# A change to a kernel

A Trainium2 kernel in raw Bass. Each change is traced through the code before it is run; then its result is given, and at the end why.

## The inputs

From the reference program:

~~~python
kernel_name = 'mk_lm_tower_d1_tok_ids256_r4_0626ef'
~~~

The reference program's inputs, by name, type and shape:

~~~text
x: int32 [8, 256]
L0_tok_emb: float32 [50257, 64]
L0_tok_W: float32 [64, 64, 9]
L0_tok_b: float32 [64]
L0_attn_W_ih_0: float32 [256, 64]
L0_attn_W_hh_0: float32 [256, 256]
L0_attn_b_ih_0: float32 [256]
L0_attn_b_hh_0: float32 [256]
L0_attn_W_ih_1: float32 [256, 256]
L0_attn_W_hh_1: float32 [256, 256]
L0_attn_b_ih_1: float32 [256]
L0_attn_b_hh_1: float32 [256]
L0_attn_fc_w: float32 [64, 256]
L0_attn_fc_b: float32 [64]
L0_ffn_router_w: float32 [8, 64]
L0_ffn_w1: float32 [8, 64, 64]
L0_ffn_b1: float32 [8, 64]
L0_ffn_w2: float32 [8, 64, 64]
L0_ffn_b2: float32 [8, 64]
~~~

## The kernel

This version passes the check below. Lines that stand in the diff are not repeated here, as marked.

~~~python
import concourse.bass as bass
from concourse import mybir
from contextlib import ExitStack
F32 = mybir.dt.float32
BF16 = mybir.dt.bfloat16
I32 = mybir.dt.int32
U32 = mybir.dt.uint32
ALU = mybir.AluOpType
ACT = mybir.ActivationFunctionType
AX = mybir.AxisListType
BATCH, TIME = 8, 256
VOCAB, D, TAPS = 50257, 64, 9
HID = 256
EXPERTS = 8
HALO = TAPS // 2
PAD = 2 * HALO
STEPS = 16
# ... lines 18 to 24 stand in the diff
FT = (WIN + 127) // 128
PAIRS = EXPERTS // 2
EPS = 1e-5
def hi(ap):
    return ap.bitcast(BF16)[..., 1::2]
def build(nc, ids, table, conv_w, conv_b, wih0, whh0, bih0, bhh0, wih1, whh1, bih1, bhh1,
          fc_w, fc_b, router, w1, b1, w2, b2, ident, sel, expert_no, out):
    out_v = out.rearrange("b t d -> t b d")
    with ExitStack() as ctx:
        def sb(name, shape, dt=F32):
            return ctx.enter_context(nc.sbuf_tensor(name, shape, dt))
        def bank(name):
            return ctx.enter_context(nc.psum_tensor(name, [128, 512], F32))
# ... lines 38 to 45 stand in the diff
        conv_sb = sb("conv_sb", [128, FT, D])
        fc_sb = sb("fc_sb", [128, KT, D])
        conv_bias = sb("conv_bias", [D, 1])
        fc_bias = sb("fc_bias", [D, 1])
        router_sb = sb("router_sb", [D, EXPERTS])
        w1_sb = sb("w1_sb", [D + 1, EXPERTS * D])
        w2_sb = sb("w2_sb", [128, PAIRS, D])
        b2_sb = sb("b2_sb", [EXPERTS, D])
        id_sb = sb("id_sb", [128, 128])
        sel_f = sb("sel_f", [PARTS * EXPERTS, PAIRS * 128])
        sel_sb = sb("sel_sb", [PARTS * EXPERTS, PAIRS * 128], BF16)
        eno_sb = sb("eno_sb", [128, EXPERTS])
        ones = sb("ones", [1, SUB * BATCH], BF16)
        half_neg = sb("half_neg", [128, 1])
        warm = sb("warm", [1, 1])
        ids_sb = sb("ids_sb", [TOK, TILES], I32)
        start_f = sb("start_f", [TOK, TILES])
        start_row = sb("start_row", [TOK, TILES], U32)
        row_now = sb("row_now", [TOK, 1], U32)
        window = sb("window", [TOK, WIN])
        winT = sb("winT", [128, FT, TOK])
        convT = sb("convT", [D, TOK])
        h_now = sb("h_now", [TOK, D])
        h_all = sb("h_all", [TOK, TILES * D])
# ... lines 70 to 76 stand in the diff
        h2 = sb("h2", [TOK, D])
        xn2 = sb("xn2", [TOK, D + 1])
        x2T = sb("x2T", [D + 1, TOK])
        hx = sb("hx", [TOK, D])
# ... lines 81 to 87 stand in the diff
        c1 = sb("c1", [TOK, EXPERTS])
        c2 = sb("c2", [TOK, EXPERTS])
        comb = sb("comb", [TOK, PARTS, EXPERTS])
        combT = sb("combT", [PARTS * EXPERTS, TOK])
        act = sb("act", [128, PAIRS, TOK])
        actc = sb("actc", [128, PAIRS, TOK])
        yT = sb("yT", [D, TOK])
        o_sb = sb("o_sb", [TOK, D])
        pre = [[bank(f"pre{l}{j}") for j in range(2)] for l in range(2)]
        bank_t, bank_a, bank_f, bank_u = bank("bank_t"), bank("bank_a"), bank("bank_f"), bank("bank_u")
        pre_v = [[p[:, 0:KT * SUB * 24].rearrange("p (m s c) -> p m s c", m=KT, s=SUB) for p in pl] for pl in pre]
        winT_ps = bank_t[:, :].rearrange("p (f t) -> p f t", t=TOK)
        cb_ps = winT_ps
        win4_ps, convT_ps = bank_a[0:64, 0:128], bank_a[0:D, 128:256]
        h_ps, xT_ps = bank_a[:, 256:256 + D], bank_a[0:D + 1, 320:448]
        fcT_ps, h2_ps, x2T_ps = bank_f[0:D, 0:128], bank_f[:, 128:128 + D], bank_f[0:D + 1, 192:320]
        logit_ps, combT_ps = bank_f[:, 320:328], bank_f[0:24, 336:464]
        u_ps = bank_u[:, :].rearrange("p (e t) -> p e t", t=TOK)
        yT_ps, y_ps = bank_u[0:D, 0:128], bank_u[:, 128:128 + D]
        ld_ids, ld_rnn0, ld_rnn1, ld_conv, ld_moe, ld_misc, ld_bias = (
            sem(n) for n in ("ld_ids", "ld_rnn0", "ld_rnn1", "ld_conv", "ld_moe", "ld_misc", "ld_bias"))
        init_done, split0, split1, split_own, moe_ready, starts_ready = (
            sem(n) for n in ("init_done", "split0", "split1", "split_own", "moe_ready", "starts_ready"))
        prod_done = [sem("prod_done0"), sem("prod_done1")]
        sum_done = [sem("sum_done0"), sem("sum_done1")]
        tanh_done = [sem("tanh_done0"), sem("tanh_done1")]
# ... lines 114 to 127 stand in the diff
        block = ctx.enter_context(nc.Block())
        FULL = dict(gather=True, l0=True, l1_old=True, l1_new=True, a=True, f1=True, f2=True)
        def only(**k):
            return {**dict.fromkeys(FULL, False), **k}
        FIRST = [(-1, only(a=True, gather=True)), (0, only(l0=True, l1_new=True, a=True, gather=True)),
                 (1, {**FULL, "f2": False}), (2, FULL)]
        LAST = [(TILES - 2, {**FULL, "gather": False}), (TILES - 1, {**FULL, "a": False, "gather": False}), (TILES, only(l1_old=True, f1=True, f2=True)),
                (TILES + 1, only(f2=True))]
        LOOP = (3, TILES - 2)
        def periods(eng, body):
            for i, has in FIRST:
                body(i, has)
            with eng.Fori(*LOOP) as i:
                body(i, FULL)
            for i, has in LAST:
                body(i, has)
        def reach(eng, semaphore, value):
            if isinstance(value, int) and value <= 0:
                return
            eng.wait_ge(semaphore, value)
        def waits_apart(eng, *waits):
            eng.wait_ge(init_done, 6)
            for semaphore, value in waits:
                reach(eng, semaphore, value)
        def l1_here(has, s):
            return has["l1_old"] if s < LAG else has["l1_new"]
        @block.sync
# ... lines 155 to 166 stand in the diff
            sp.dma_start(bias1[0:1, 0, :], bih1).then_inc(ld_rnn1, 16)
            sp.dma_start(b1_tmp[:], bhh1).then_inc(ld_rnn1, 16)
            sp.dma_start(w1_sb[0:D, :], w1).then_inc(ld_moe, 16)
            sp.dma_start(w1_sb[D:D + 1, :], b1).then_inc(ld_moe, 16)
            sp.dma_start(w2_sb[:], w2.rearrange("(g p) d -> p g d", p=128)).then_inc(ld_moe, 16)
            sp.dma_start(b2_sb[:], b2).then_inc(ld_moe, 16)
            sp.dma_start(router_sb[:], router).then_inc(ld_moe, 16)
            sp.dma_start(sel_f[:], sel).then_inc(ld_moe, 16)
            sp.dma_start(eno_sb[:], expert_no).then_inc(ld_moe, 16)
            def store(t):
                sp.wait_ge(o_done, t + 1)
                sp.dma_start(out_v[bass.ds(t * STEPS, STEPS), :, :], o_sb[:]).then_inc(stored, 16)
            with sp.Fori(0, TILES) as t:
                store(t)
            sp.wait_ge(stored, 16 * TILES)
        @block.gpsimd
        def _(pool):
            nc.gpsimd.memset(half_neg[:], -0.5).then_inc(init_done, 1)
            nc.gpsimd.memset(xn[:, D:D + 1], 1.0).then_inc(init_done, 1)
            nc.gpsimd.memset(xn2[:, D:D + 1], 1.0).then_inc(init_done, 1)
            pool.wait_ge(init_done, 6)
            pool.wait_ge(starts_ready, 1)
            def gather(t):
                reach(pool, win_t, t)
                reach(pool, gathered, 16 * t)
                nc.gpsimd.tensor_copy(row_now[:], start_row[:, bass.ds(t, 1)])
                pool.drain()
                pool.indirect_dma_start(out=window[:, :], out_offset=None, in_=table,
                                        in_offset=bass.IndirectOffsetOnAxis(ap=row_now[:, 0:1], axis=0)
# ... lines 196 to 203 stand in the diff
                    reach(pool, rw_done, t)
                    nc.gpsimd.tensor_tensor(gap[:, 0:1], top[:, 0:1], top[:, 1:2], ALU.subtract)
                    nc.gpsimd.tensor_tensor(gap[:, 1:2], top[:, 1:2], top[:, 0:1], ALU.subtract).then_inc(gap_done, 1)
                    waits_apart(pool, (topi_done, t + 1), (rw_done, t + 1))
                    nc.gpsimd.tensor_scalar(share[:], rw[:], 0.5, 0.5, ALU.mult, ALU.add).then_inc(share_done, 1)
                    waits_apart(pool, (share_done, t + 1))
                    nc.gpsimd.tensor_scalar(c1[:], eno_sb[:], top_f[:, 0:1], share[:, 0:1], ALU.is_equal, ALU.mult)
                    nc.gpsimd.tensor_scalar(c2[:], eno_sb[:], top_f[:, 1:2], share[:, 1:2], ALU.is_equal, ALU.mult).then_inc(c12, 1)
# ... lines 212 to 217 stand in the diff
                    nc.gpsimd.tensor_copy(h_all[:, bass.ds(t * D, D)], h_now[:]).then_inc(h_saved, 1)
                    waits_apart(pool, (st1, t + 1))
                    nc.gpsimd.tensor_scalar(ve1[:], mv1[:, 1:2], EPS, None, ALU.add).then_inc(var1, 1)
                    pool.wait_ge(var1, t + 1)
                    nc.gpsimd.tensor_tensor(rs1[:], ve1[:], half_neg[:], ALU.pow).then_inc(rs1_done, 1)
                    waits_apart(pool, (xT_t, t), (rs1_done, t + 1))
                    nc.gpsimd.tensor_scalar(xn[:, 0:D], h_now[:], mv1[:, 0:1], rs1[:], ALU.subtract, ALU.mult).then_inc(xn_done, 1)
                if has["f1"]:
                    t = i - 1
                    waits_apart(pool, (st2, t + 1))
                    nc.gpsimd.tensor_scalar(ve2[:], mv2[:, 1:2], EPS, None, ALU.add).then_inc(var2, 1)
                    pool.wait_ge(var2, t + 1)
                    nc.gpsimd.tensor_tensor(rs2[:], ve2[:], half_neg[:], ALU.pow).then_inc(rs2_done, 1)
                    waits_apart(pool, (x2T_t, t), (rs2_done, t + 1))
                    nc.gpsimd.tensor_scalar(xn2[:, 0:D], h2[:], mv2[:, 0:1], rs2[:], ALU.subtract, ALU.mult).then_inc(xn2_done, 1)
                    pool.wait_ge(xn2_done, t + 1)
                    reach(pool, o_done, t)
                    nc.gpsimd.tensor_tensor(hx[:], h2[:], xn2[:, 0:D], ALU.add).then_inc(hx_done, 1)
            periods(pool, body)
        @block.scalar
        def _(ac):
            ac.dma_start(conv_sb[:, 0:FT - 1, :], conv_w[0:(FT - 1) * 128, :].rearrange("(f p) d -> p f d", p=128)).then_inc(ld_conv, 16)
            ac.dma_start(conv_sb[0:WIN - (FT - 1) * 128, FT - 1, :], conv_w[(FT - 1) * 128:WIN, :]).then_inc(ld_conv, 16)
            ac.dma_start(fc_sb[:], fc_w.rearrange("(k p) d -> p k d", p=128)).then_inc(ld_conv, 16)
            ac.dma_start(conv_bias[:], conv_b).then_inc(ld_misc, 16)
            ac.dma_start(fc_bias[:], fc_b).then_inc(ld_misc, 16)
            ac.wait_ge(init_done, 6)
            nc.scalar.activation(warm[:], half_neg[0:1, :], ACT.Gelu)
            ac.wait_ge(ld_misc, 32)
            def tanh(l, i, s, slot):
                ac.wait_ge(sum_done[l], 16 * i + (s + 1 - LAG * l))
                nc.scalar.activation(hid[l][:, slot, :, 0, :], z[l][:], ACT.Tanh).then_inc(tanh_done[l], 1)
            def filler(i, has, s, b):
# ... lines 251 to 295 stand in the diff
                for s in range(STEPS):
                    if has["l0"]:
                        tanh(0, i, s, s)
                    filler(i, has, s, 0)
                    if l1_here(has, s):
                        tanh(1, i, s, (s - LAG) % STEPS)
                    filler(i, has, s, 1)
            periods(ac, body)
        @block.vector
        def _(dve):
            for l in range(2):
                nc.vector.memset(hid[l][:, STEPS - 1], 0.0).then_inc(init_done, 1)
            nc.vector.memset(ones[:], 1.0).then_inc(init_done, 1)
            dve.wait_ge(ld_ids, 16)
            nc.vector.tensor_scalar(start_f[:], ids_sb[:], float(-HALO), float(VOCAB - 1 + HALO), ALU.max, ALU.min).then_inc(split_own, 1)
            dve.wait_ge(split_own, 1)
            nc.vector.tensor_scalar(start_row[:], start_f[:], float(PAD - HALO), None, ALU.add).then_inc(starts_ready, 1)
            own = [1]
            def split(w, done):
                for p in (1, 2):
                    ins = nc.vector.tensor_tensor(w[:, p, :], w[:, p - 1, :], hi(w[:, p - 1, :]), ALU.subtract)
                    if p == 1:
                        own[0] += 1
                        ins.then_inc(split_own, 1)
# ... lines 320 to 329 stand in the diff
                dve.wait_ge(ld_rnn1, 64)
                nc.vector.tensor_tensor(bias1[:, 0, :], bias1[:, 0, :], b1_tmp[:], ALU.add).then_inc(split_own, 1)
# ... lines 332 to 338 stand in the diff
            def count(l, i, s):
                return 16 * i + (s + 1 - LAG * l)
            def add_groups(l, i, s, slot):
                dve.wait_ge(prod_done[l], count(l, i, s))
# ... lines 343 to 412 stand in the diff
                        nc.vector.tensor_tensor(o_sb[:], y_ps, hx[:], ALU.add).then_inc(o_done, 1)
            def body(i, has):
                for s in range(STEPS):
# ... lines 416 to 429 stand in the diff
        @block.tensor
        def _(pe):
            mm = nc.tensor.matmul
            pe.wait_ge(init_done, 6)
            pe.wait_ge(ld_conv, 64)
            def recurrent(l, i, s, slot):
                reach(pe, state_ready[l], 16 * i + (s - LAG * l))
                prev = (slot - 1) % STEPS
                for k in range(KT):
                    moving = hi(hid[l][:, prev, k].rearrange("p c b -> p (c b)"))
                    for m in range(KT):
                        for p in range(PARTS):
                            w = hi(whh_sb[l][:, p, k * HID + m * 128:k * HID + m * 128 + 128])
                            last = mm(pre_v[l][slot // SUB][:, m, slot % SUB, :], w, moving,
# ... lines 444 to 463 stand in the diff
                              hid[1][:, j * SUB:(j + 1) * SUB, k, 0, :],
# ... lines 465 to 559 stand in the diff
                for s in range(STEPS):
                    if has["l0"]:
                        recurrent(0, i, s, s)
                    filler(i, has, s, 0)
                    if l1_here(has, s):
                        recurrent(1, i, s, (s - LAG) % STEPS)
                    filler(i, has, s, 1)
            periods(pe, body)
_NAMES = ["ids", "table", "conv_w", "conv_b", "wih0", "whh0", "bih0", "bhh0", "wih1", "whh1", "bih1", "bhh1",
          "fc_w", "fc_b", "router", "w1", "b1", "w2", "b2", "ident", "sel", "expert_no"]
def kernel(**inputs):
    import numpy as np
    import concourse.bacc as bacc
    from concourse.bass_utils import run_bass_kernel_spmd
    v = {k: np.asarray(a) for k, a in inputs.items()}
    emb = v["L0_tok_emb"]
    selector = np.zeros((PARTS, EXPERTS, PAIRS, 2, D), np.float32)
    for e in range(EXPERTS):
        selector[:, e, e // 2, e % 2, :] = 1.0
    a = {
        "ids": v["x"].T.reshape(TILES, TOK).T,
        "table": np.concatenate([np.repeat(emb[:1], PAD, 0), emb, np.repeat(emb[-1:], PAD, 0)]),
        "conv_w": v["L0_tok_W"].transpose(2, 1, 0).reshape(WIN, D),
        "conv_b": v["L0_tok_b"].reshape(D, 1),
        "wih0": v["L0_attn_W_ih_0"].T, "whh0": v["L0_attn_W_hh_0"].T,
        "bih0": v["L0_attn_b_ih_0"].reshape(1, HID), "bhh0": v["L0_attn_b_hh_0"].reshape(1, HID),
        "wih1": v["L0_attn_W_ih_1"].T, "whh1": v["L0_attn_W_hh_1"].T,
        "bih1": v["L0_attn_b_ih_1"].reshape(1, HID), "bhh1": v["L0_attn_b_hh_1"].reshape(1, HID),
        "fc_w": v["L0_attn_fc_w"].T, "fc_b": v["L0_attn_fc_b"].reshape(D, 1),
        "router": v["L0_ffn_router_w"].T,
        "w1": v["L0_ffn_w1"].transpose(1, 0, 2).reshape(D, EXPERTS * D), "b1": v["L0_ffn_b1"].reshape(1, EXPERTS * D),
        "w2": v["L0_ffn_w2"].reshape(EXPERTS * D, D), "b2": v["L0_ffn_b2"],
        "ident": np.eye(128, dtype=np.float32),
        "sel": selector.reshape(PARTS * EXPERTS, PAIRS * 128),
        "expert_no": np.tile(np.arange(EXPERTS, dtype=np.float32), (TOK, 1)),
    }
    nc = bacc.Bacc("TRN2", target_bir_lowering=False, num_devices=1)
    arrays, args = {}, []
    for name in _NAMES:
        x = np.ascontiguousarray(a[name])
        arrays[f"in_{name}"] = x
        args.append(nc.dram_tensor(f"in_{name}", x.shape, mybir.dt.from_np(x.dtype), kind="ExternalInput").ap())
    out = nc.dram_tensor("out", (BATCH, TIME, D), F32, kind="ExternalOutput").ap()
    build(nc, *args, out)
    r = run_bass_kernel_spmd(nc, [arrays], core_ids=[0])
    return r.results[0]["out"]
~~~

## The check

Each version is built for the chip and then run in the instruction-level simulator with its race detector on. The run must end, and the outputs must be finite and agree with the reference within bounds. A version can fail by a data race, a semaphore race, a deadlock, NaN or inf, wrong values, a read of memory that it has not written, or a refusal by the build. The simulator fills memory that was never written with NaN and refuses most reads of bytes that still belong to an earlier tile.

## Change 1, to the kernel above

~~~diff
--- before.py
+++ after.py
@@ -18,7 +18,7 @@
 TOK = STEPS * BATCH
 TILES = TIME // STEPS
 SUB = 8
-LAG = SUB + 1
+LAG = SUB + 2
 PARTS = 3
 KT = HID // 128
 WIN = TAPS * D
@@ -38,8 +38,8 @@
         def sem(name):
             return ctx.enter_context(nc.semaphore(name))
         whh_sb = [sb(f"whh{l}", [128, PARTS, KT * HID]) for l in range(2)]
-        wih1_sb = sb("wih1_sb", [128, PARTS, KT * HID])
-        wih0_sb = sb("wih0_sb", [D + 1, PARTS, HID])
+        wih1_sb = sb("wih1_sb", [128, KT * HID])
+        wih0_sb = sb("wih0_sb", [D + 1, HID])
         bias1 = sb("bias1", [1, PARTS, HID])
         b_tmp = sb("b_tmp", [D + 1, HID])
         b1_tmp = sb("b1_tmp", [1, HID])
@@ -70,7 +70,7 @@
         stats1, mv1, ve1, rs1 = sb("stats1", [TOK, 6]), sb("mv1", [TOK, 2]), sb("ve1", [TOK, 1]), sb("rs1", [TOK, 1])
         stats2, mv2, ve2, rs2 = sb("stats2", [TOK, 6]), sb("mv2", [TOK, 2]), sb("ve2", [TOK, 1]), sb("rs2", [TOK, 1])
         xn = sb("xn", [TOK, D + 1])
-        xT = sb("xT", [D + 1, STEPS, PARTS, BATCH])
+        xT = sb("xT", [D + 1, STEPS * BATCH])
         hid = [sb(f"hid{l}", [128, STEPS, KT, PARTS, BATCH]) for l in range(2)]
         z = [sb(f"z{l}", [128, KT, BATCH]) for l in range(2)]
         fcT = sb("fcT", [D, TOK])
@@ -81,7 +81,6 @@
         top = sb("top", [TOK, 8])
         top_i = sb("top_i", [TOK, 8], U32)
         top_f = sb("top_f", [TOK, 2])
-        logit = sb("logit", [TOK, EXPERTS])
         gap = sb("gap", [TOK, 2])
         rw = sb("rw", [TOK, 2])
         share = sb("share", [TOK, 2])
@@ -114,14 +113,14 @@
         rest_done = [sem("rest_done0"), sem("rest_done1")]
         state_ready = [sem("state_ready0"), sem("state_ready1")]
         (gathered, win_t, win_sb, conv_done, conv_sb_done, h_t, h_sb, st1a, st1, var1, rs1_done, xn_done,
-         xT_t, xT_sb, xT_rest, xT_done) = (sem(n) for n in (
+         xT_t, xT_sb) = (sem(n) for n in (
              "gathered", "win_t", "win_sb", "conv_done", "conv_sb_done", "h_t", "h_sb", "st1a", "st1", "var1",
-             "rs1_done", "xn_done", "xT_t", "xT_sb", "xT_rest", "xT_done"))
+             "rs1_done", "xn_done", "xT_t", "xT_sb"))
         (fc_done, fc_sb_done, h2_t, h2_done, st2a, st2, var2, rs2_done, xn2_done, x2T_t, x2T_sb, logit_done, hx_done,
-         logit_sb, top_done, topi_done, gap_done, rw_done, c12, comb_hi, comb_rest, comb_done, combT_t, combT_sb,
+         top_done, topi_done, gap_done, rw_done, c12, comb_hi, comb_rest, comb_done, combT_t, combT_sb,
          u_done, cb_done, index_done, act_done, actc_done, y_done, yT_sb, y_t, o_done, stored) = (sem(n) for n in (
              "fc_done", "fc_sb_done", "h2_t", "h2_done", "st2a", "st2", "var2", "rs2_done", "xn2_done", "x2T_t", "x2T_sb",
-             "logit_done", "hx_done", "logit_sb", "top_done", "topi_done", "gap_done", "rw_done", "c12", "comb_hi",
+             "logit_done", "hx_done", "top_done", "topi_done", "gap_done", "rw_done", "c12", "comb_hi",
              "comb_rest", "comb_done", "combT_t", "combT_sb", "u_done", "cb_done", "index_done", "act_done", "actc_done",
              "y_done", "yT_sb", "y_t", "o_done", "stored"))
         h_saved, share_done = sem("h_saved"), sem("share_done")
@@ -155,12 +154,12 @@
         def _(sp):
             sp.dma_start(ids_sb[:], ids).then_inc(ld_ids, 16)
             sp.dma_start(id_sb[:], ident).then_inc(ld_conv, 16)
-            sp.dma_start(wih0_sb[0:D, 0, :], wih0).then_inc(ld_bias, 16)
-            sp.dma_start(wih0_sb[D:D + 1, 0, :], bih0).then_inc(ld_bias, 16)
+            sp.dma_start(wih0_sb[0:D, :], wih0).then_inc(ld_bias, 16)
+            sp.dma_start(wih0_sb[D:D + 1, :], bih0).then_inc(ld_bias, 16)
             sp.dma_start(b_tmp[D:D + 1, :], bhh0).then_inc(ld_bias, 16)
             sp.dma_start(whh_sb[0][:, 0, :].rearrange("p (k m) -> p k m", k=KT),
                          whh0.rearrange("(k p) m -> p k m", p=128)).then_inc(ld_rnn0, 16)
-            sp.dma_start(wih1_sb[:, 0, :].rearrange("p (k m) -> p k m", k=KT),
+            sp.dma_start(wih1_sb[:].rearrange("p (k m) -> p k m", k=KT),
                          wih1.rearrange("(k p) m -> p k m", p=128)).then_inc(ld_rnn1, 16)
             sp.dma_start(whh_sb[1][:, 0, :].rearrange("p (k m) -> p k m", k=KT),
                          whh1.rearrange("(k p) m -> p k m", p=128)).then_inc(ld_rnn1, 16)
@@ -196,8 +195,6 @@
                                         ).then_inc(gathered, 16)
             gather(0)
             def body(i, has):
-                if has["gather"]:
-                    gather(i + 2)
                 if has["f2"]:
                     t = i - 2
                     pool.wait_ge(top_done, t + 1)
@@ -212,6 +209,8 @@
                     pool.wait_ge(c12, t + 1)
                     reach(pool, combT_t, t)
                     nc.gpsimd.tensor_tensor(comb[:, 0, :], c1[:], c2[:], ALU.add).then_inc(comb_hi, 1)
+                if has["gather"]:
+                    gather(i + 2)
                 if has["a"]:
                     t = i + 1
                     pool.wait_ge(h_sb, t + 1)
@@ -251,45 +250,46 @@
                 at = (s, b)
                 if has["a"]:
                     t = i + 1
-                    if at in ((2, 0), (2, 1)):
-                        k = 2 * b
+                    if at == (4, 1):
                         ac.wait_ge(win_t, t + 1)
-                        nc.scalar.copy(winT[:, k:k + 2, :], winT_ps[:, k:k + 2, :]).then_inc(win_sb, 1)
-                    if at == (3, 0):
+                        nc.scalar.copy(winT[:, 0:2, :], winT_ps[:, 0:2, :]).then_inc(win_sb, 1)
+                    if at == (5, 0):
+                        nc.scalar.copy(winT[:, 2:4, :], winT_ps[:, 2:4, :]).then_inc(win_sb, 1)
+                    if at == (5, 1):
                         nc.scalar.copy(winT[0:64, 4, :], win4_ps).then_inc(win_sb, 1)
-                    if at == (8, 1):
+                    if at == (7, 0):
                         ac.wait_ge(conv_done, t + 1)
                         nc.scalar.activation(convT[:], convT_ps, ACT.Identity, bias=conv_bias[:]).then_inc(conv_sb_done, 1)
-                    if at == (9, 1):
+                    if at == (8, 0):
                         ac.wait_ge(h_t, t + 1)
                         reach(ac, xn_done, t)
                         nc.scalar.copy(h_now[:], h_ps).then_inc(h_sb, 1)
                     if at == (12, 1):
                         ac.wait_ge(xT_t, t + 1)
-                        nc.scalar.copy(xT[:, :, 0, :], xT_ps.rearrange("p (s b) -> p s b", b=BATCH)).then_inc(xT_sb, 1)
+                        nc.scalar.copy(xT[:], xT_ps).then_inc(xT_sb, 1)
                 if has["f1"]:
                     t = i - 1
-                    if at == (10, 0):
+                    if at == (11, 0):
                         ac.wait_ge(fc_done, t + 1)
                         nc.scalar.activation(fcT[:], fcT_ps, ACT.Identity, bias=fc_bias[:]).then_inc(fc_sb_done, 1)
-                    if at == (14, 1):
+                if has["f2"]:
+                    t = i - 2
+                    if at == (0, 0):
                         ac.wait_ge(x2T_t, t + 1)
                         nc.scalar.copy(x2T[:], x2T_ps).then_inc(x2T_sb, 1)
-                if has["f2"]:
-                    t = i - 2
-                    if at == (1, 1):
+                    if at == (4, 0):
                         ac.wait_ge(gap_done, t + 1)
-                        reach(ac, c12, t)
+                        reach(ac, share_done, t)
                         nc.scalar.activation(rw[:], gap[:], ACT.Tanh, scale=0.5).then_inc(rw_done, 1)
-                    if at == (5, 0):
-                        ac.wait_ge(combT_t, t + 1)
-                        nc.scalar.copy(combT[:], combT_ps).then_inc(combT_sb, 1)
-                    if at in ((5, 1), (6, 0), (6, 1), (7, 0)):
-                        g = (s * 2 + b) - 11
+                    if at in ((6, 0), (6, 1), (7, 1), (8, 1)):
+                        g = ((6, 0), (6, 1), (7, 1), (8, 1)).index(at)
                         if g == 0:
                             ac.wait_ge(u_done, t + 1)
                         nc.scalar.activation(act[:, g, :], u_ps[:, g, :], ACT.Gelu).then_inc(act_done, 1)
-                    if at == (13, 0):
+                    if at == (9, 0):
+                        ac.wait_ge(combT_t, t + 1)
+                        nc.scalar.copy(combT[:], combT_ps).then_inc(combT_sb, 1)
+                    if at == (14, 0):
                         ac.wait_ge(y_done, t + 1)
                         nc.scalar.copy(yT[:], yT_ps).then_inc(yT_sb, 1)
             def body(i, has):
@@ -320,10 +320,8 @@
                         dve.wait_ge(split_own, own[0])
                 ins.then_inc(done, 1)
             dve.wait_ge(ld_bias, 48)
-            nc.vector.tensor_tensor(wih0_sb[D:D + 1, 0, :], wih0_sb[D:D + 1, 0, :], b_tmp[D:D + 1, :], ALU.add).then_inc(split_own, 1)
+            nc.vector.tensor_tensor(wih0_sb[D:D + 1, :], wih0_sb[D:D + 1, :], b_tmp[D:D + 1, :], ALU.add).then_inc(split_own, 1)
             own[0] += 1
-            dve.wait_ge(split_own, own[0])
-            split(wih0_sb, split0)
             dve.wait_ge(ld_rnn0, 16)
             split(whh_sb[0], split0)
             def prepare_late():
@@ -332,7 +330,6 @@
                 own[0] += 1
                 dve.wait_ge(split_own, own[0])
                 split(bias1, split1)
-                split(wih1_sb, split1)
                 split(whh_sb[1], split1)
                 dve.wait_ge(ld_moe, 16 * 7)
                 nc.vector.tensor_copy(sel_sb[:], sel_f[:]).then_inc(moe_ready, 1)
@@ -343,70 +340,61 @@
                 nc.vector.tensor_reduce(
                     z[l][:], pre_v[l][slot // SUB][:, :, slot % SUB, :].rearrange("p m (c b) -> p m b c", c=PARTS),
                     axis=AX.X, op=ALU.add).then_inc(sum_done[l], 1)
-            def split_state(l, i, s, slot):
-                dve.wait_ge(tanh_done[l], count(l, i, s))
+            def split_state(l, i, s, slot, second):
                 h = hid[l][:, slot]
-                nc.vector.tensor_tensor(h[:, :, 1, :], h[:, :, 0, :], hi(h[:, :, 0, :]), ALU.subtract).then_inc(rest_done[l], 1)
-                dve.wait_ge(rest_done[l], count(l, i, s))
-                nc.vector.tensor_tensor(h[:, :, 2, :], h[:, :, 1, :], hi(h[:, :, 1, :]), ALU.subtract).then_inc(state_ready[l], 1)
+                if not second:
+                    dve.wait_ge(tanh_done[l], count(l, i, s))
+                    nc.vector.tensor_tensor(h[:, :, 1, :], h[:, :, 0, :], hi(h[:, :, 0, :]), ALU.subtract).then_inc(rest_done[l], 1)
+                else:
+                    dve.wait_ge(rest_done[l], count(l, i, s))
+                    nc.vector.tensor_tensor(h[:, :, 2, :], h[:, :, 1, :], hi(h[:, :, 1, :]), ALU.subtract).then_inc(state_ready[l], 1)
             def filler(i, has, s, b):
                 at = (s, b)
                 if has["a"]:
                     t = i + 1
-                    if at == (10, 0):
+                    if at == (9, 0):
                         dve.wait_ge(h_sb, t + 1)
                         reach(dve, xn_done, t)
                         nc.vector.bn_stats(stats1[:], h_now[:]).then_inc(st1a, 1)
-                    if at == (10, 1):
+                    if at == (9, 1):
                         waits_apart(dve, (st1a, t + 1))
                         nc.vector.bn_aggr(mv1[:], stats1[:]).then_inc(st1, 1)
-                    if at == (13, 0):
-                        dve.wait_ge(xT_sb, t + 1)
-                        nc.vector.tensor_tensor(xT[:, :, 1, :], xT[:, :, 0, :], hi(xT[:, :, 0, :]), ALU.subtract).then_inc(xT_rest, 1)
-                    if at == (13, 1):
-                        dve.wait_ge(xT_rest, t + 1)
-                        nc.vector.tensor_tensor(xT[:, :, 2, :], xT[:, :, 1, :], hi(xT[:, :, 1, :]), ALU.subtract).then_inc(xT_done, 1)
                 if has["f1"]:
                     t = i - 1
-                    if at == (11, 0):
+                    if at == (12, 1):
                         dve.wait_ge(h2_t, t + 1)
                         reach(dve, hx_done, t)
                         dve.wait_ge(h_saved, t + 1)
                         nc.vector.tensor_tensor(h2[:], h2_ps, h_all[:, bass.ds(t * D, D)], ALU.add).then_inc(h2_done, 1)
-                    if at == (11, 1):
+                    if at == (13, 0):
                         dve.wait_ge(h2_done, t + 1)
                         nc.vector.bn_stats(stats2[:], h2[:]).then_inc(st2a, 1)
-                    if at == (12, 0):
+                    if at == (13, 1):
                         waits_apart(dve, (st2a, t + 1))
                         nc.vector.bn_aggr(mv2[:], stats2[:]).then_inc(st2, 1)
                 if has["f2"]:
                     t = i - 2
-                    if at == (0, 0):
-                        dve.wait_ge(logit_done, t + 1)
-                        reach(dve, gap_done, t)
-                        nc.vector.tensor_copy(logit[:], logit_ps).then_inc(logit_sb, 1)
-                        waits_apart(dve, (logit_sb, t + 1))
-                        nc.vector.max(top[:], logit[:]).then_inc(top_done, 1)
-                    if at == (0, 1):
+                    if at == (2, 1):
+                        waits_apart(dve, (logit_done, t + 1))
+                        nc.vector.max(top[:], logit_ps).then_inc(top_done, 1)
+                    if at == (3, 0):
                         waits_apart(dve, (top_done, t + 1))
-                        nc.vector.max_index(top_i[:], top[:], logit[:]).then_inc(index_done, 1)
-                    if at == (1, 0):
+                        nc.vector.max_index(top_i[:], top[:], logit_ps).then_inc(index_done, 1)
+                    if at == (3, 1):
                         dve.wait_ge(index_done, t + 1)
-                        reach(dve, c12, t)
                         nc.vector.tensor_copy(top_f[:], top_i[:, 0:2]).then_inc(topi_done, 1)
-                    if at == (3, 0):
+                    if at == (6, 0):
                         dve.wait_ge(comb_hi, t + 1)
                         nc.vector.tensor_tensor(comb[:, 1, :], comb[:, 0, :], hi(comb[:, 0, :]), ALU.subtract).then_inc(comb_rest, 1)
-                    if at == (3, 1):
+                    if at == (6, 1):
                         dve.wait_ge(comb_rest, t + 1)
                         nc.vector.tensor_tensor(comb[:, 2, :], comb[:, 1, :], hi(comb[:, 1, :]), ALU.subtract).then_inc(comb_done, 1)
-                    k = 2 * s + b
-                    if 13 <= k < 17:
-                        g = k - 13
+                    g = 2 * s + b - 21
+                    if 0 <= g < PAIRS:
                         dve.wait_ge(act_done, PAIRS * t + (g + 1))
                         dve.wait_ge(cb_done, t + 1)
                         nc.vector.tensor_tensor(actc[:, g, :], act[:, g, :], cb_ps[:, g, :], ALU.mult).then_inc(actc_done, 1)
-                    if at == (14, 0):
+                    if at == (15, 0):
                         dve.wait_ge(y_t, t + 1)
                         dve.wait_ge(hx_done, t + 1)
                         reach(dve, stored, 16 * t)
@@ -416,14 +404,17 @@
                     slot1 = (s - LAG) % STEPS
                     if has["l0"]:
                         add_groups(0, i, s, s)
+                    if l1_here(has, s - 1):
+                        split_state(1, i, s - 1, (slot1 - 1) % STEPS, 1)
                     filler(i, has, s, 0)
                     if has["l0"]:
-                        split_state(0, i, s, s)
+                        split_state(0, i, s, s, 0)
+                        split_state(0, i, s, s, 1)
                     if l1_here(has, s):
                         add_groups(1, i, s, slot1)
                     filler(i, has, s, 1)
                     if l1_here(has, s):
-                        split_state(1, i, s, slot1)
+                        split_state(1, i, s, slot1, 0)
                 if isinstance(i, int) and i == -1:
                     prepare_late()
             periods(dve, body)
@@ -444,20 +435,16 @@
                                       start=False, stop=(k == KT - 1 and p == PARTS - 1), skip_group_check=True)
                 last.then_inc(prod_done[l], 1)
             def input0(j, m):
-                moving = hi(xT[:, j * SUB:(j + 1) * SUB].rearrange("p s c b -> p (s c b)"))
-                for p in range(PARTS):
-                    mm(pre_v[0][j][:, m].rearrange("p s c -> p (s c)"), hi(wih0_sb[:, p, m * 128:m * 128 + 128]),
-                       moving, start=(m == 0 and p == 0), stop=False, skip_group_check=True)
-            def input1(j, m):
-                dst = pre_v[1][j][:, m]
-                for k in range(KT):
-                    moving = hi(hid[0][:, j * SUB:(j + 1) * SUB, k].rearrange("p s c b -> p s (c b)"))
+                mm(pre_v[0][j][:, m, :, 0:BATCH], wih0_sb[:, m * 128:m * 128 + 128],
+                   xT[:, j * SUB * BATCH:(j + 1) * SUB * BATCH], start=(m == 0), stop=False, skip_group_check=True)
+            def input1(j, m, k):
+                dst = pre_v[1][j][:, m, :, 0:BATCH]
+                mm(dst, wih1_sb[:, k * HID + m * 128:k * HID + m * 128 + 128],
+                   hid[0][:, j * SUB:(j + 1) * SUB, k, 0, :], start=(m == 0 and k == 0), stop=False, skip_group_check=True)
+                if k == KT - 1:
                     for p in range(PARTS):
-                        mm(dst, hi(wih1_sb[:, p, k * HID + m * 128:k * HID + m * 128 + 128]), moving,
-                           start=(m == 0 and k == 0 and p == 0), stop=False, skip_group_check=True)
-                for p in range(PARTS):
-                    mm(dst[:, :, 0:BATCH], hi(bias1[:, p, m * 128:m * 128 + 128]),
-                       ones[:].rearrange("p (s b) -> p s b", b=BATCH), start=False, stop=False, skip_group_check=True)
+                        mm(dst, hi(bias1[:, p, m * 128:m * 128 + 128]),
+                           ones[:].rearrange("p (s b) -> p s b", b=BATCH), start=False, stop=False, skip_group_check=True)
             def fc(i, j):
                 for k in range(KT):
                     last = mm(fcT_ps[:, j * SUB * BATCH:(j + 1) * SUB * BATCH], fc_sb[:, k, :],
@@ -465,95 +452,101 @@
                               start=(k == 0), stop=(k == KT - 1), skip_group_check=True)
                 return last
             def filler(i, has, s, b):
+                w = 2 * s + b
                 at = (s, b)
-                if at == (0, 0) and has["l1_old"]:
-                    if isinstance(i, int) and i == TILES:
+                if w < 4 and has["l1_old"]:
+                    if isinstance(i, int) and i == TILES and w == 0:
                         pe.wait_ge(state_ready[0], 16 * TILES)
-                    input1(1, 0)
-                if at == (0, 1) and has["l1_old"]:
-                    input1(1, 1)
-                if s == 8 and has["l1_new"]:
-                    if isinstance(i, int) and i == 0 and b == 0:
-                        pe.wait_ge(split1, 3)
-                    input1(0, b)
+                    input1(1, w // 2, w % 2)
+                if 16 <= w < 20 and has["l1_new"]:
+                    if isinstance(i, int) and i == 0 and w == 16:
+                        pe.wait_ge(split1, 2)
+                    if w == 16:
+                        pe.wait_ge(state_ready[0], 16 * i + SUB)
+                    input1(0, w // 2 - 8, w % 2)
                 if at == (2, 1) and has["l0"]:
                     input0(1, 0)
-                if at == (3, 0) and has["l0"]:
+                if at == (5, 1) and has["l0"]:
                     input0(1, 1)
                 if has["a"]:
                     t = i + 1
-                    if at == (1, 0):
-                        pe.wait_ge(gathered, 16 * (t + 1))
-                        for f in range(3):
-                            nc.tensor.transpose(winT_ps[:, f, :], window[:, f * 128:(f + 1) * 128], id_sb[:])
-                    if at == (1, 1):
-                        nc.tensor.transpose(winT_ps[:, 3, :], window[:, 384:512], id_sb[:])
-                        nc.tensor.transpose(win4_ps, window[:, 512:576], id_sb[:]).then_inc(win_t, 1)
-                    k = 2 * s + b - 11
-                    if 0 <= k < FT:
-                        if k == 0:
+                    f = 2 * (w - 6)
+                    if 0 <= f < FT:
+                        if f == 0:
+                            pe.wait_ge(gathered, 16 * (t + 1))
+                        for f in range(f, min(f + 2, FT)):
+                            rows = min(128, WIN - f * 128)
+                            dst = winT_ps[:, f, :] if f < FT - 1 else win4_ps
+                            last = nc.tensor.transpose(dst, window[:, f * 128:f * 128 + rows], id_sb[:])
+                        if f == FT - 1:
+                            last.then_inc(win_t, 1)
+                    f = 2 * (w - 12)
+                    if 0 <= f < FT:
+                        if f == 0:
                             pe.wait_ge(win_sb, 3 * (t + 1))
-                        rows = 128 if k < FT - 1 else WIN - (FT - 1) * 128
-                        last = mm(convT_ps, conv_sb[0:rows, k, :], winT[0:rows, k, :], start=(k == 0), stop=(k == FT - 1))
-                        if k == FT - 1:
+                        for f in range(f, min(f + 2, FT)):
+                            rows = min(128, WIN - f * 128)
+                            last = mm(convT_ps, conv_sb[0:rows, f, :], winT[0:rows, f, :], start=(f == 0), stop=(f == FT - 1))
+                        if f == FT - 1:
                             last.then_inc(conv_done, 1)
-                    if at == (9, 0):
+                    if at == (7, 1):
                         waits_apart(pe, (conv_sb_done, t + 1))
                         nc.tensor.transpose(h_ps, convT[:], id_sb[0:D, 0:D]).then_inc(h_t, 1)
                     if at == (12, 0):
                         pe.wait_ge(xn_done, t + 1)
                         nc.tensor.transpose(xT_ps, xn[:], id_sb[:]).then_inc(xT_t, 1)
-                    if at == (14, 1):
-                        pe.wait_ge(xT_done, t + 1)
+                    if at == (14, 0):
+                        pe.wait_ge(xT_sb, t + 1)
                         if isinstance(i, int) and i == -1:
-                            pe.wait_ge(split0, 2)
+                            pe.wait_ge(split_own, 2)
+                            pe.wait_ge(split0, 1)
                         input0(0, 0)
                     if at == (15, 0):
                         input0(0, 1)
                 if has["f1"]:
                     t = i - 1
-                    if at == (2, 0):
+                    if at == (4, 0):
                         fc(i, 0)
-                    if at == (9, 1):
+                    if at == (10, 1):
                         pe.wait_ge(state_ready[1], 16 * (t + 1))
                         fc(i, 1).then_inc(fc_done, 1)
-                    if at == (10, 1):
+                    if at == (11, 1):
                         waits_apart(pe, (fc_sb_done, t + 1))
                         nc.tensor.transpose(h2_ps, fcT[:], id_sb[0:D, 0:D]).then_inc(h2_t, 1)
-                    if at == (14, 0):
+                    if at == (15, 1):
                         pe.wait_ge(xn2_done, t + 1)
                         nc.tensor.transpose(x2T_ps, xn2[:], id_sb[:]).then_inc(x2T_t, 1)
-                    if at == (15, 1):
+                if has["f2"]:
+                    t = i - 2
+                    if at == (2, 0):
                         pe.wait_ge(x2T_sb, t + 1)
-                        if isinstance(i, int) and i == 1:
+                        if isinstance(i, int) and i == 2:
                             pe.wait_ge(ld_moe, 16 * 7)
                             pe.wait_ge(moe_ready, 1)
                         mm(logit_ps, x2T[0:D, :], router_sb[:], start=True, stop=True).then_inc(logit_done, 1)
-                if has["f2"]:
-                    t = i - 2
-                    if at in ((3, 1), (4, 0), (4, 1), (5, 0)):
-                        g = 2 * s + b - 7
-                        if g == 0:
+                    if w in (9, 10):
+                        if w == 9:
                             reach(pe, o_done, t)
-                        last = mm(u_ps[:, g, :], w1_sb[:, g * 128:(g + 1) * 128], x2T[:], start=True, stop=True)
-                        if g == PAIRS - 1:
+                        for g in range(2 * (w - 9), 2 * (w - 9) + 2):
+                            last = mm(u_ps[:, g, :], w1_sb[:, g * 128:(g + 1) * 128], x2T[:], start=True, stop=True)
+                        if w == 10:
                             last.then_inc(u_done, 1)
-                    if at == (4, 1):
+                    if at == (7, 0):
                         pe.wait_ge(comb_done, t + 1)
                         nc.tensor.transpose(combT_ps, comb[:].rearrange("p c e -> p (c e)"), id_sb[:]).then_inc(combT_t, 1)
-                    if at == (6, 0):
+                    if at == (10, 0):
                         pe.wait_ge(combT_sb, t + 1)
                         for g in range(PAIRS):
                             last = mm(cb_ps[:, g, :], sel_sb[:, g * 128:(g + 1) * 128], hi(combT[:]), start=True, stop=True)
                         last.then_inc(cb_done, 1)
-                    k = 2 * s + b - 20
-                    if 0 <= k < PAIRS:
-                        if k == 0:
+                    if w in (25, 26):
+                        if w == 25:
                             pe.wait_ge(actc_done, PAIRS * (t + 1))
-                        mm(yT_ps, w2_sb[:, k, :], actc[:, k, :], start=(k == 0), stop=False)
-                    if k == PAIRS:
+                        for g in range(2 * (w - 25), 2 * (w - 25) + 2):
+                            mm(yT_ps, w2_sb[:, g, :], actc[:, g, :], start=(g == 0), stop=False)
+                    if w == 27:
                         mm(yT_ps, b2_sb[:], combT[0:EXPERTS, :], start=False, stop=True).then_inc(y_done, 1)
-                    if at == (13, 1):
+                    if at == (14, 1):
                         waits_apart(pe, (yT_sb, t + 1))
                         nc.tensor.transpose(y_ps, yT[:], id_sb[0:D, 0:D]).then_inc(y_t, 1)
             def body(i, has):
~~~

### Trace

1. Hunks in order.
- `LAG` 9 to 10; `wih1_sb`, `wih0_sb`, `xT` lose the PARTS axis; `logit`, `xT_rest`, `xT_done`, `logit_sb` removed.
- Sync: loads follow the new shapes.
- Pool: `gather(i + 2)` moves after the f2 block (`window`, `win_t`, `gathered`).
- ACT filler re-timed; the x2T copy moves to f2 (0,0); `rw` waits `share_done` t instead of `c12` t.
- DVE: splits of `wih0_sb`, `wih1_sb` and `xT` removed; `split_state` halved, with layer 1's second half at the next step; `max` and `max_index` read `logit_ps` (bank_f); waits on `gap_done` and `c12` dropped.
- PE: `input0`/`input1` become fp32 and write only `[..., 0:BATCH]` of `pre_v`; `split0` wait 1, `split1` wait 2, `split_own` wait 2; filler re-timed.

2. The deferred half: `if l1_here(has, s - 1): split_state(1, i, s - 1, ..., 1)`. At s=0 the argument is -1 < LAG, so it tests `l1_old`.
- Period 0 has `l1_old` false: skipped at s=0..10, run at s=11..15 (five increments of `state_ready[1]`), while first halves ran at s=10..15 (six).
- Period 1, s=0: waits `rest_done[1]` >= count(1,1,-1) = 16+0-10 = 6, met; slot (6-1)=5, the slot of period 0 step 15. PE `recurrent(1,1,0)` needs 16-10 = 6, supplied here.
- Period 16 (`l1_old` only): runs at s=0..10, the last with count 256+10-10 = 256. Total 5+15·16+11 = 256, and `fc(i,1)` needs 16·16 = 256 at (10,1). The counts agree.

3. Setup counts. `split0` now gets one increment and `split1` two, matching the waits. `split_own` reaches 2 from the bias add, 3 from the `whh_sb[0]` split. The PE waits `split_own >= 2` then `split0 >= 1`; increments come from one FIFO engine, and DVE waits on own[0]=3 before `split0` rises, so the bias row is complete. `wih1_sb` is covered by `ld_rnn1` 64 before `split1`.

4. `pre_v` columns 8..23 are no longer written by the input matmuls. `start=True` on m=0 clears the bits of the whole bank on all four quadrants, as the Trainium skill, PSUM — Partial Sum Buffer, states; a later unflagged matmul overwrites where the bit is clear. `recurrent` with k=0, p=0 writes all 24 columns of a slot: it adds on 0..7 and overwrites 8..23. `add_groups` reads only that slot, after `prod_done`. No unwritten byte is read, and the sum is right.

5. `input1(1, ·)` at w=0..3 of period i fills `pre[1][1]`, used from s=2 (slot 8); w=3 is (1,1), in time. Last DVE read: slot 15 at s=9 of period i-1, ordered by `state_ready[1]` waited at s=10. It reads `hid[0]` slot 15 part 0, covered by `recurrent(0,i,0)` waiting 16i, and in period 16, where `l0` is false, by PE's own wait for `state_ready[0]` >= 16 * TILES at w=0. ACT rewrites `hid[0]` slot 8 at s=8 after `sum_done`, behind later matmuls. `input1(0, ·)` at w=16..19 is used from s=10; slot 7 of `pre[1][0]` was read at s=1. Closed. `input0(1,0)` at (2,1), `input0(1,1)` at (5,1) precede s=8; `input0(0,·)` at (14,0), (15,0) follow the s=7 read.

6. `top` overwrite without `gap_done`. `max` at (2,1) of period i+1 follows DVE (6,0) of period i, which waits `comb_hi` t+1; Pool raises it after waiting `c12`, `share_done`, `rw_done`, which follows `gap_done`. The first gap subtract carries no increment, as before. `top_f` is closed by the same chain through `c12`. `rw` is closed by `share_done` t.

7. bank_f, where DVE now reads `logit_ps` at (2,1) and (3,0). PE writes `fc(i,0)` into `fcT_ps` (bank_f, partitions 0..63) at (4,0). Is it ordered after `max_index`?
- PE order in s=4: `recurrent(0,i,4)` waits `state_ready[0]` >= 16i+4, raised by DVE `split_state(0,i,3,3,1)`, which comes after filler (3,0) on the DVE queue. Completion of that later DVE instruction carries the order, periods 2..15.
- Period 16 has `l0` false. PE before (4,0): `recurrent(1,16,3)` waits `state_ready[1]` >= 256+3-10 = 249, raised by the second half at DVE s=3, placed before `filler(i, has, 3, 0)`. `recurrent(1,16,4)` comes after PE filler (4,0).
- PE waits between: (2,0) `x2T_sb`; (2,1), (3,0), (3,1) have none in period 16, since `a` and `l0` are false. So `fc(16,0)` is ordered after DVE (2,1) `max`, but not after `max_index` at (3,0).
- The two touch different columns (0..63 against 320..327) of one bank, quadrants 0 and 1. The same skill page says a TensorE write and a VectorE read on one bank and quadrant collide even at disjoint columns. In the passing code `logit_ps` was copied at (0,0), and `fc` at (2,0) was ordered through layer 1's state. Here nothing orders the pair in period 16.

8. `fc(i,0)` opens with `start=True` and closes at k=1, and `fc(i,1)` is its own group, so the `combT_ps` transpose at (7,0) between them breaks no accumulation.

9. Other bank_f pairs. PE `combT_ps` (7,0), ACT read (9,0), PE `fc(i,1)` (10,1): in full periods ordered through `tanh(0,9)`; in period 16 `tanh(1,16,9)` follows ACT (9,0) and leads to 256. ACT x2T copy at (0,0) precedes the logit matmul through `x2T_sb`. PE x2T transpose (15,1) follows DVE `h2_ps` read via `xn2_done`. In period 17 there is no f1.

10. bank_t. Transposes into `winT_ps` at w=6,7 follow last period's `actc` reads, since PE waited `actc_done` at w=25. `cb_ps` at (10,0) follows `win_sb` waited at w=12. Closed.

11. bank_a. ACT reads `winT_ps` and `win4_ps` after `win_t`; conv waits all three copies; `h_ps` waits `conv_sb_done`. PE `xT_ps` at (12,0) waits `xn_done`, after `h_sb`. ACT overwriting `xT` at (12,1) follows `xT_t`, after `input0(1,1)` at (5,1). Ordered.

12. bank_u. The u matmuls wait `o_done` t; Gelu waits `u_done`; `yT_ps` waits `actc_done`, after all `act_done`. `x2T` overwrite at (0,0) follows `x2T_t`, behind the previous u matmuls.

13. Deadlock through the moved gather. Pool period i: f2 needs `top_done` (2,1), `rw_done` ACT (4,0); then `gather(i+2)` needs `win_t` i+2, raised at PE (4,0). PE's `gathered` wait at (3,0) is for the gather of period i-1. DVE (6,0) waits `comb_hi`, which needs `combT_t` t from the period before. Pool `o_done` t at the end of period i comes from DVE (15,0) of the same period, which needs `hx_done` from period i-1; PE (15,1) needs only `xn2_done`, raised earlier. ACT (4,0) waits `gap_done`, needing `topi`-free `top_done`. No cycle appears.

14. Operands. `max` and `max_index` each take one PSUM input; whether the builder accepts it, the Trainium skill does not say. The strided PSUM output was already used by the bias matmul.

15. Weighing. Counts, values and written bytes check out. One pair is unordered: PE `fc(16,0)` writing bank_f against DVE `max_index` reading `logit_ps` in period 16, where layer 0's chain is absent. The lines of `fc` at 462-465 show no wait. The forecast is a PSUM bank conflict, with some chance of a pass if the detector compares bytes only.

Verdict before the run: it fails with a data race (chance of passing: 40 in 100).

### Result

The version failed with a data race.

~~~text
PsumBankConflict: PSUM bank conflict (core 0): PE WRITE(bank_f) and the earlier DVE READ(bank_f) both use PSUM bank 6, partitions 0-31, and nothing orders them: the earlier instruction is DVE instruction #1748 and engine PE is only synchronized with DVE instructions through #1747.
Prior Instruction I-2423 : DVE MaxIndex wait:S[top_done]>=15 out=[dt.uint32@top_i_set:[[8, 128], [1, 8]]] in=[dt.float32@top_set:[[8, 128], [1, 8]], dt.float32@bank_f_set+320:[[512, 128], [1, 8]]]  update:S[index_done]++1
Current Instruction I-5423 :  PE Matmult out=[dt.float32@bank_f_set:[[512, 64], [1, 64]]] in=[dt.float32@hid1_set:[[768, 128], [48, 8], [1, 8]], dt.float32@fc_sb_set:[[128, 128], [1, 64]]] start_tensor_calc=True stop_tensor_calc=False tile_size=(128, 64) tile_position=(0, 0) 
~~~

## Trying a fix

Step 7 found this fault: DVE #1748 is the `max_index` of period 16 (`top_done>=15`), PE is ordered only through #1747, `max`, and I-5423 opens `fc(16, 0)`. The repair must order `fc` after `index_done` 15, which equals `fc`'s own `t`.

~~~diff
--- before.py
+++ after.py
@@ -507,4 +507,5 @@
                     t = i - 1
                     if at == (4, 0):
+                        reach(pe, index_done, t)
                         fc(i, 0)
                     if at == (10, 1):
~~~

Period i's `max_index` raises `index_done` to i-1, exactly the `t` of `fc(i, 0)`; period 1 has value 0 and `reach` skips it. DVE (3,0) depends only on PE work before (4,0), so no cycle arises. Later increments follow DVE's own wait on the counted one. The other `bank_f` pairs in periods 16 and 17 have direct waits. A fault hidden in those last two periods is the remaining risk. Chance of passing: 87 in 100.

The patched version passed the check.

The run confirms that no detector report remains; the patched version was not run on a chip. The patch cures the fault. In periods 2..15 the order already held; only period 16's overlap with `max_index` is given up. "#1747, `max`" is false: both halves of `split_state` for s = 2 stand between `max` and `max_index`, so #1747 is the second half. "Direct waits" is false for `h2_ps`, where Pool's `xn2_done` carries the order, and for `max_index` in period 17, where PE's wait on the later `comb_done` orders the transpose into `combT_ps` after it.

## Why change 1 failed

The deciding rule comes from the Trainium skill, PSUM — Partial Sum Buffer: a TensorE write and a VectorE read in one bank and quadrant at the same time collide even at disjoint columns. In the original kernel `max_index` read the SBUF copy `logit`, and the PSUM read stood at (0,0), ordered before `fc` at (2,0) by layer 1's recurrence waits.

On a chip an overlap would raise a collision error and could corrupt the expert indices (not run).

The trace in hindsight. The forecast was right, and step 7 decided it. Step 9 is false in one link: `tanh(0, i, 9, 9)` comes before ACT's `filler(i, has, 9, 0)`, so it cannot order the read of `combT_ps` before `fc(i, 1)`. The pair is still ordered, by PE's wait on `combT_sb` at (10,0) and by layer 1's tanh at s = 9 through `state_ready[1]`. The result settles two doubts: the detector judges by bank and quadrant rather than by bytes (step 15), and the build accepts `max` and `max_index` with a PSUM input (step 14). The patched version passed with the one added wait.

To carry over. When an engine's access is moved onto PSUM or re-timed, and its order against another engine's access to the same bank and quadrant comes only from another chain's semaphore, trace the periods where that chain is switched off. Judge the pair by bank and quadrant, not by columns.
